# A change to a kernel

A Trainium2 kernel in raw Bass. Each change is traced through the code before it is run; then its result is given, and at the end why.

## The inputs

The reference program's inputs, by name, type and shape:

~~~text
x: float32 [32, 64, 128]
ctx_1024: float32 [32, 64, 128]
g_xattn: float32 [1]
g_ffn: float32 [1]
L0_xattn_Wq: float32 [128, 128]
L0_xattn_bq: float32 [128]
L0_xattn_Wk: float32 [128, 128]
L0_xattn_bk: float32 [128]
L0_xattn_Wv: float32 [128, 128]
L0_xattn_bv: float32 [128]
L0_xattn_Wo: float32 [128, 128]
L0_xattn_bo: float32 [128]
L0_ffn_router_w: float32 [128, 8]
L0_ffn_expert_bias: float32 [8]
L0_ffn_w1: float32 [8, 128, 128]
L0_ffn_w2: float32 [8, 128, 128]
L0_ffn_w3: float32 [8, 128, 128]
L0_ffn_sw1: float32 [128, 128]
L0_ffn_sw2: float32 [128, 128]
L0_ffn_sw3: float32 [128, 128]
~~~

## The kernel

This version passes the check below. Parts that the changes do not touch are left out, as marked.

~~~python
from contextlib import ExitStack
import numpy as np
import concourse.bass as bass
from concourse import mybir
F32 = mybir.dt.float32
F32R = mybir.dt.float32r
I32 = mybir.dt.int32
ALU = mybir.AluOpType
ACT = mybir.ActivationFunctionType
AX_X = mybir.AxisListType.X
D = 128
HEADS, HD = 16, 8
SEQ = 64
CHUNK = 512
PAIRS = CHUNK // D
UNITS = 2 * PAIRS
UH = HEADS // 2
QUAD = 32
COLT = D // QUAD
EXPERTS = 8
ALL_E = EXPERTS + 1
EPS = 1e-5
# ... lines 23 to 30 stand in the diff
    c[:, C_ID:C_ID + D] = np.eye(D)
    c[p, C_EYE + p % QUAD] = 1.0
    for b in range(2):
        c[b * SEQ:b * SEQ + QUAD, C_NEG + b * SEQ:C_NEG + (b + 1) * SEQ] = -1.0
    den = c[:, C_DEN:C_DEN + 64].reshape(D, 2, 2, 2, HD)
    for b in range(2):
# ... lines 37 to 48 stand in the diff
    with ctx:
        def sb(name, shape, dt=F32):
            return ctx.enter_context(nc.sbuf_tensor(name, shape, dt))
        def bank(name):
# ... lines 53 to 72 stand in the diff
        bias_sum = sb("bias_sum", [D, D])
        bias_row = sb("bias_row", [D, D])
        ident = cst[:, C_ID:C_ID + D]
        eye = cst[:, C_EYE:C_EYE + QUAD]
        low = cst[:, C_LOW:C_LOW + 64]
        xc = sb("xc", [D, PAIRS, D])
        ctxT = sb("ctxT", [D, CHUNK])
        xn = sb("xn", [D, PAIRS, D])
        xnT = sb("xnT", [D, CHUNK])
        qT = sb("qT", [D, CHUNK])
        kT = sb("kT", [D, CHUNK])
        q_blk = sb("q_blk", [D, HEADS, CHUNK])
# ... lines 85 to 88 left out
        m_all = sb("m_all", [D, 16])
        m_exp = sb("m_exp", [D, 2, 512], F32R)
        P = sb("P", [D, 2, HEADS, SEQ])
        rden = sb("rden", [D, D])
# ... lines 93 to 99 stand in the diff
        cv = [sb(f"cv{n}", [D, PAIRS]) for n in range(2)]
        mean = [sb(f"mean{n}", [D, PAIRS]) for n in range(2)]
        neg_half = [sb(f"neg_half{n}", [D, PAIRS]) for n in range(2)]
# ... lines 103 to 107 left out
        lg = sb("lg", [D, PAIRS, EXPERTS])
        lmax = sb("lmax", [D, PAIRS])
        lexp = sb("lexp", [D, PAIRS, EXPERTS])
        lsum = sb("lsum", [D, PAIRS])
        score = sb("score", [D, PAIRS, EXPERTS])
        biased = sb("biased", [D, PAIRS, EXPERTS])
        above = sb("above", [D, PAIRS, EXPERTS, EXPERTS])
# ... lines 115 to 121 stand in the diff
        SC = [bank("SC0"), bank("SC1")]
        AV = bank("AV")
# ... lines 124 to 134 stand in the diff
        set_dve = sem("set_dve")
        tg_ready = sem("tg_ready")
        bias_mm = sem("bias_mm")
        bias_ready = sem("bias_ready")
# ... lines 139 to 145 left out
        k_mm = sem("k_mm")
        k_ready = sem("k_ready")
        v_mm = sem("v_mm")
        v_ready = sem("v_ready")
        q_mm = sem("q_mm")
        q_ready = sem("q_ready")
# ... lines 152 to 155 left out
        m_ready = sem("m_ready")
        mexp_ready = sem("mexp_ready")
        shift_mm = sem("shift_mm")
        p_ready = sem("p_ready")
        av_mm = sem("av_mm")
        rden_ready = sem("rden_ready")
        u_ready = sem("u_ready")
        wo_mm = sem("wo_mm")
# ... lines 164 to 170 stand in the diff
        lexp_ready = sem("lexp_ready")
        gate_step = sem("gate_step")
        a1_mm = sem("a1_mm")
        a3_mm = sem("a3_mm")
        th_ready = sem("th_ready")
        sl_ready = sem("sl_ready")
# ... lines 177 to 230 stand in the diff
            store(NCH - 2)
            store(NCH - 1)
            sp.wait_ge(acc_free, 16 * (NCH + 1))
# ... lines 234 to 246 stand in the diff
                at = NEWTON_STEPS * n
                for step in range(NEWTON):
                    wait(pool, s, at)
                    pool.tensor_tensor(t[:], y[:], y[:], ALU.mult).then_inc(s, 1)
                    pool.wait_ge(s, at + 1)
                    pool.tensor_tensor(t[:], t[:], v[:], ALU.mult).then_inc(s, 1)
                    pool.wait_ge(s, at + 2)
                    pool.tensor_tensor(t[:], t[:], three_halves[:], ALU.add).then_inc(s, 1)
                    pool.wait_ge(s, at + 3)
                    pool.tensor_tensor(y[:], y[:], t[:], ALU.mult).then_inc(s, 1)
                    at = at + 4
            def residual(n):
                pool.wait_ge(x_in, 16 * (n + 1))
# ... lines 260 to 296 stand in the diff
                    wait(act, av_mm, PAIRS * n + u // 2 - 1)
# ... lines 298 to 341 stand in the diff
                dve.bn_stats(st[k][:, t, :], src[:, t, :]).then_inc(ln_step[k], 1)
            def norm_seed(n, k):
                s, at = ln_step[k], LN_STEPS * n + PAIRS
                even, odd = st[k][:, :, 0:3], st[k][:, :, 3:6]
                dve.wait_ge(s, at)
                dve.tensor_tensor(dm[k][:], even[:, :, 1], odd[:, :, 1], ALU.subtract).then_inc(s, 1)
                dve.tensor_tensor(sm[k][:], even[:, :, 1], odd[:, :, 1], ALU.add).then_inc(s, 1)
                dve.tensor_tensor(cv[k][:], even[:, :, 2], odd[:, :, 2], ALU.add).then_inc(s, 1)
                dve.wait_ge(s, at + 1)
                dve.scalar_tensor_tensor(out=dm[k][:], in0=dm[k][:], scalar=0.25, in1=dm[k][:],
                                         op0=ALU.mult, op1=ALU.mult).then_inc(s, 1)
                dve.wait_ge(s, at + 2)
                dve.tensor_scalar(mean[k][:], sm[k][:], 0.5, None, ALU.mult).then_inc(s, 1)
                dve.wait_ge(s, at + 3)
                dve.tensor_scalar(cv[k][:], cv[k][:], 1.0 / D, EPS, ALU.mult, ALU.add).then_inc(s, 1)
                dve.wait_ge(s, at + 6)
                wait(dve, newton[k], NEWTON_STEPS * n)
                dve.tensor_tensor(var[k][:], cv[k][:], dm[k][:], ALU.add).then_inc(s, 1)
                dve.wait_ge(s, at + 7)
                dve.tensor_scalar(neg_half[k][:], var[k][:], -0.5, None, ALU.mult).then_inc(s, 1)
# ... lines 362 to 365 left out
                dve.tensor_scalar(rstd[k][:].bitcast(I32), half[k][:].bitcast(I32), -1.0, RSQRT_SEED,
                                  ALU.mult, ALU.add).then_inc(seeded[k], 1)
            def norm_apply(n, k, src, dst, done):
                dve.wait_ge(newton[k], NEWTON_STEPS * (n + 1))
                for t in range(PAIRS):
                    last = dve.tensor_scalar(dst[:, t, :], src[:, t, :], mean[k][:, t:t + 1], rstd[k][:, t:t + 1],
                                             ALU.subtract, ALU.mult)
                last.then_inc(done, 1)
            def x_stats(n):
                dve.wait_ge(x_in, 16 * (n + 1))
                for t in range(PAIRS):
                    norm_stats(n, 0, xc, t)
                norm_seed(n, 0)
# ... lines 379 to 387 stand in the diff
                        at = a * (QUAD + 2 * HD) + b * HD
                        last = dve.tensor_scalar(flat[:, :, at:at + HD], src[:, :, a, :],
                                                 cst[:, C_MASK + b:C_MASK + b + 1], None, ALU.mult)
                last.then_inc(v_ready, 1)
            def unit_max(n, u):
                at = UNITS * n + u
                dve.wait_ge(s_mm, at + 1)
                wait(dve, m_ready, at)
                dve.tensor_reduce(m_part[:], SC[u % 2][:].rearrange("p (k c) -> p k c", c=QUAD), AX_X, ALU.max,
                                  apply_transpose=True).then_inc(part_ready, 1)
                dve.wait_ge(part_ready, at + 1)
                for b in range(2):
                    last = dve.tensor_copy(m_other[b * SEQ:b * SEQ + QUAD, :],
                                           m_part[b * SEQ + QUAD:(b + 1) * SEQ, :])
                last.then_inc(other_ready, 1)
                dve.wait_ge(other_ready, at + 1)
                wait(dve, mexp_ready, at)
                dve.tensor_tensor(m_all[:], m_part[:], m_other[:], ALU.max).then_inc(m_ready, 1)
            def normalise(n, t):
                at = PAIRS * n + t
                dve.wait_ge(av_mm, at + 1)
                wait(dve, u_ready, at)
                dve.reciprocal(rden[:], AV[:, D:2 * D]).then_inc(rden_ready, 1)
                dve.wait_ge(rden_ready, at + 1)
                wait(dve, wo_mm, at)
                dve.tensor_tensor(U[:], AV[:, 0:D], rden[:], ALU.mult).then_inc(u_ready, 1)
            def residual(n, m, t):
                at = PAIRS * n + t
                dve.wait_ge(wo_mm, at + 1)
                if t == 0:
                    dve.wait_ge(xres_ready, n + 1)
                    wait(dve, x2n_ready, n)
                    if m is not None:
                        dve.wait_ge(acc_done, ALL_E * m + 1)
                dve.scalar_tensor_tensor(out=x2[:, t, :], in0=M1[:, t * D:(t + 1) * D], scalar=tg[:, 0:1],
                                         in1=xres[:, t, :], op0=ALU.mult, op1=ALU.add).then_inc(x2_ready, 1)
                dve.wait_ge(x2_ready, at + 1)
                norm_stats(n, 1, x2, t)
            def gates_of(n):
                s, at = gate_step, GATE_STEPS * n
                k = [0]
                def step(ins):
                    k[0] += 1
                    ins.then_inc(s, 1)
                    dve.wait_ge(s, at + k[0])
# ... lines 433 to 435 left out
                dve.tensor_copy(lg[:].rearrange("p t e -> p (t e)"), M1[:, 0:PAIRS * EXPERTS]).then_inc(lg_ready, 1)
                dve.wait_ge(lg_ready, n + 1)
                step(dve.tensor_reduce(lmax[:], lg[:], AX_X, ALU.max))
                dve.tensor_tensor(lg[:], lg[:], over(lmax), ALU.subtract).then_inc(ldiff_ready, 1)
                dve.wait_ge(lexp_ready, n + 1)
# ... lines 441 to 447 stand in the diff
                same = level[:].rearrange("p t e f -> p (t e) f")
                step(dve.tensor_tensor(above[:], other, by_expert(biased), ALU.is_gt))
                step(dve.tensor_tensor(level[:], other, by_expert(biased), ALU.is_ge))
                step(dve.tensor_tensor(level[:].rearrange("p t e f -> p t (e f)"),
                                       level[:].rearrange("p t e f -> p t (e f)"),
                                       low.unsqueeze(1).to_broadcast([D, PAIRS, EXPERTS * EXPERTS]), ALU.mult))
                step(dve.tensor_tensor(pairwise, pairwise, same, ALU.max))
                step(dve.tensor_reduce(rank[:].rearrange("p t e -> p (t e)"), pairwise, AX_X, ALU.add))
                step(dve.scalar_tensor_tensor(out=rank[:], in0=rank[:], scalar=1.5, in1=score[:],
                                              op0=ALU.is_lt, op1=ALU.mult))
                step(dve.tensor_scalar(gate[:], rank[:], tg[:, 1:2], None, ALU.mult))
# ... lines 459 to 480 stand in the diff
                    dve.wait_ge(acc_free, 16 * (n + 1))
                else:
# ... lines 483 to 572 stand in the diff
                    tok = slice(t * D + b * SEQ, t * D + (b + 1) * SEQ)
                    last = pe.matmul(SC[u % 2][b * SEQ:(b + 1) * SEQ, :], kT[:, tok], q_blk[:, hs:hs + UH, tok],
                                     start=True, stop=False, skip_group_check=True)
                last.then_inc(s_mm, 1)
            def shift(n, u):
                pe.wait_ge(mexp_ready, UNITS * n + u + 1)
                pe.matmul(SC[u % 2][:], negr[:], m_exp[:, u % 2, :], start=False, stop=True,
                          skip_group_check=True).then_inc(shift_mm, 1)
            def attention(n, t):
                pe.wait_ge(p_ready, UNITS * n + 2 * t + 2)
                pe.wait_ge(v_ready, n + 1)
                wait(pe, u_ready, PAIRS * n + t)
                for r in range(2):
                    for a in range(2):
                        for j in range(COLT):
                            hd = 4 * j + 2 * r + a
                            pe.matmul(AV[j * QUAD:(j + 1) * QUAD, r * SEQ:(r + 1) * SEQ], v_w[:, t, hd, :],
                                      P[:, t % 2, hd, :], start=(a == 0), stop=(a == 1), skip_group_check=True)
                for a in range(2):
                    for j in range(COLT):
                        den = cst[:, C_DEN + a * QUAD:C_DEN + (a + 1) * QUAD]
                        last = pe.matmul(AV[j * QUAD:(j + 1) * QUAD, D:2 * D], den,
                                         P[:, t % 2, 4 * j + a:4 * j + a + 3:2, :], start=(a == 0), stop=(a == 1),
                                         skip_group_check=True)
                last.then_inc(av_mm, 1)
            def project_out(n, t):
                at = PAIRS * n + t
                pe.wait_ge(u_ready, at + 1)
                if t == 0:
                    wait(pe, lg_ready, n)
                else:
                    pe.wait_ge(x2_ready, at)
                for r in range(2):
                    for b in range(2):
                        last = pe.matmul(M1[b * SEQ:(b + 1) * SEQ, t * D:(t + 1) * D], U[:, r * SEQ:(r + 1) * SEQ],
                                         wob[:, r, b, :], start=(r == 0), stop=(r == 1), skip_group_check=True)
                last.then_inc(wo_mm, 1)
            def turn_x2(n):
                pe.wait_ge(x2n_ready, n + 1)
                for t in range(PAIRS):
# ... lines 613 to 643 stand in the diff
                    if u:
                        shift(n, u - 1)
                    if m is not None:
                        up3(m, u)
                        if u:
                            down(m, u - 1)
                    if u % 2 == 0 and u:
                        attention(n, u // 2 - 1)
# ... lines 652 to 694 stand in the diff
    import concourse.bacc as bacc
    from concourse.bass_utils import run_bass_kernel_spmd
    def arr(a):
        return np.ascontiguousarray(np.asarray(a))
    B, S, _ = x.shape
    woT = arr(L0_xattn_Wo).T
    wo_b = np.zeros((COLT, 2, 2, HD, 2, 2, D), woT.dtype)
# ... lines 702 to 718 stand in the diff
           for n, a in ins.items()}
    out = nc.dram_tensor("out_y", (B * S, D), F32, kind="ExternalOutput").ap()
    block_program(nc, **aps, out=out)
    r = run_bass_kernel_spmd(nc, [{"in_" + n: a for n, a in ins.items()}], core_ids=[0])
    return r.results[0]["out_y"].reshape(B, S, D)
~~~

## The check

Each version is built for the chip and then run in the instruction-level simulator with its race detector on. The run must end, and the outputs must be finite and agree with the reference within bounds. A version can fail by a data race, a semaphore race, a deadlock, NaN or inf, wrong values, a read of memory that it has not written, or a refusal by the build. The simulator fills memory that was never written with NaN and refuses most reads of bytes that still belong to an earlier tile.

## Change 1, to the kernel above

~~~diff
--- before.py
+++ after.py
@@ -23,8 +23,8 @@
 SCALE = float(HD) ** -0.5
 RSQRT_SEED = 1597463007.0
 NEWTON = 3
-C_ID, C_EYE, C_NEG, C_DEN, C_LOW, C_MASK = 0, 128, 160, 288, 352, 416
-C_ALL = 418
+C_ID, C_EYE, C_NEG, C_DEN, C_LOW, C_MASK, C_HEAD = 0, 128, 160, 288, 352, 416, 418
+C_ALL = 434
 def constants():
     c = np.zeros((D, C_ALL), np.float32)
     p = np.arange(D)
@@ -37,12 +37,12 @@
         for hh in range(2):
             den[b * SEQ:(b + 1) * SEQ, hh, hh, b, :] = 1.0
         c[b * SEQ:(b + 1) * SEQ, C_MASK + b] = 1.0
+    c[p, C_HEAD + p // HD] = 1.0
     low = c[:, C_LOW:C_LOW + 64].reshape(D, EXPERTS, EXPERTS)
     for e in range(EXPERTS):
         low[:, e, :e] = 1.0
     return c
-def block_program(nc, x, ctx_t, consts, wq_t, wk_t, wv_t, wo_t, wo_b, cols, bo, gates,
-                  router, ebias, w1, w2, w3, sw1, sw2, sw3, out):
+def block_program(nc, x, ctx_t, proj_w, rest_w, rows, w1, w2, w3, out):
     tokens = x.shape[0]
     NCH = tokens // CHUNK
     ctx = ExitStack()
@@ -53,20 +53,23 @@
             return ctx.enter_context(nc.psum_tensor(name, [D, 512], F32))
         def sem(name):
             return ctx.enter_context(nc.semaphore(name))
-        cst = sb("cst", [D, C_ALL])
-        wq = sb("wq", [D, D])
-        wk = sb("wk", [D, D])
-        wv = sb("wv", [D, D])
-        wo = sb("wo", [D, D])
-        wob = sb("wob", [D, 2, 2, D])
-        col = sb("col", [D, 3])
-        bo_row = sb("bo_row", [D, D])
-        gate_in = sb("gate_in", [D, 2])
-        rw = sb("rw", [D, EXPERTS])
-        eb = sb("eb", [D, EXPERTS])
+        proj_in = sb("proj_in", [D, proj_w.shape[1]])
+        wk, wv, wq = (proj_in[:, k * D:(k + 1) * D] for k in range(3))
+        col = proj_in[:, 3 * D:3 * D + 3]
+        rest_in = sb("rest_in", [D, rest_w.shape[1]])
+        cst = rest_in[:, 0:C_ALL]
+        wo = rest_in[:, C_ALL:C_ALL + D]
+        wob = rest_in[:, C_ALL + D:C_ALL + 5 * D].rearrange("p (a b n) -> p a b n", a=2, b=2)
+        rw = rest_in[:, C_ALL + 5 * D:C_ALL + 5 * D + EXPERTS]
+        rows_in = sb("rows_in", [D, rows.shape[0]])
+        bo_row = rows_in[:, 0:D]
+        eb = rows_in[:, D:D + EXPERTS]
+        gate_in = rows_in[:, D + EXPERTS:D + EXPERTS + 2]
         W1 = sb("W1", [D, ALL_E, D])
         W2 = sb("W2", [D, ALL_E, D])
         W3 = sb("W3", [D, ALL_E, D])
+        W1h, W1l, W3h, W3l = (sb(n, [D, ALL_E, D], F32R) for n in ("W1h", "W1l", "W3h", "W3l"))
+        rwh, rwl = sb("rwh", [D, EXPERTS], F32R), sb("rwl", [D, EXPERTS], F32R)
         negr = sb("negr", [D, D], F32R)
         tg = sb("tg", [D, 2])
         bv_rep = sb("bv_rep", [D, D])
@@ -93,7 +96,7 @@
         U = sb("U", [D, D])
         x2 = sb("x2", [D, PAIRS, D])
         x2n = sb("x2n", [D, PAIRS, D])
-        x2nT = sb("x2nT", [D, CHUNK])
+        x2h, x2l = sb("x2h", [D, CHUNK], F32R), sb("x2l", [D, CHUNK], F32R)
         st = [sb(f"st{n}", [D, PAIRS, 6]) for n in range(2)]
         dm = [sb(f"dm{n}", [D, PAIRS]) for n in range(2)]
         sm = [sb(f"sm{n}", [D, PAIRS]) for n in range(2)]
@@ -115,7 +118,7 @@
         level = sb("level", [D, PAIRS, EXPERTS, EXPERTS])
         rank = sb("rank", [D, PAIRS, EXPERTS])
         gate = sb("gate", [D, PAIRS, EXPERTS])
-        th = sb("th", [D, CHUNK])
+        th = sb("th", [D, 2, CHUNK])
         sl = sb("sl", [D, CHUNK])
         h = sb("h", [D, 2, CHUNK])
         acc = sb("acc", [D, PAIRS, D])
@@ -124,11 +127,17 @@
         M0 = bank("M0")
         M1 = bank("M1")
         A1, A3, Y = bank("A1"), bank("A3"), bank("Y")
-        base_in = sem("base_in")
-        moe_in = sem("moe_in")
+        A1s, A3s, Ys = (A1, SC[0]), (A3, SC[1]), (Y, AV)
+        proj_loaded = sem("proj_loaded")
+        rest_loaded = sem("rest_loaded")
+        up_in = sem("up_in")
+        down_in = sem("down_in")
+        split_hi = sem("split_hi")
+        split_lo = sem("split_lo")
         x_in = sem("x_in")
         ctx_in = sem("ctx_in")
-        qblk_in = sem("qblk_in")
+        q_low_ready = sem("q_low_ready")
+        q_high_ready = sem("q_high_ready")
         acc_free = sem("acc_free")
         set_pool = sem("set_pool")
         three_ready = sem("three_ready")
@@ -164,7 +173,8 @@
         x2_ready = sem("x2_ready")
         x2n_ready = sem("x2n_ready")
         x2T_mm = sem("x2T_mm")
-        x2T_ready = sem("x2T_ready")
+        x2h_ready = sem("x2h_ready")
+        x2l_ready = sem("x2l_ready")
         rt_mm = sem("rt_mm")
         lg_ready = sem("lg_ready")
         ldiff_ready = sem("ldiff_ready")
@@ -177,54 +187,50 @@
         h_ready = sem("h_ready")
         y_mm = sem("y_mm")
         acc_done = sem("acc_done")
-        BASE = 12 * 16
         LN_STEPS = PAIRS + 8
         NEWTON_STEPS = 4 * NEWTON
         GATE_STEPS = 12
-        QB = 16 * HEADS
         def wait(eng, s, value):
             if not isinstance(value, int) or value > 0:
                 eng.wait_ge(s, value)
+        def spread_on(eng, n, u):
+            eng.wait_ge(m_ready, UNITS * n + u + 1)
+            wait(eng, shift_mm, UNITS * n + u - 1)
+            eng.tensor_tensor(
+                m_exp[:, u % 2, :].rearrange("p (k c) -> p k c", c=QUAD),
+                eye.unsqueeze(1).to_broadcast([D, 16, QUAD]),
+                m_all[:, :].unsqueeze(2).to_broadcast([D, 16, QUAD]), ALU.mult)\
+                .then_inc(mexp_ready, 1)
         block = ctx.enter_context(nc.Block())
         @block.sync
         def _(sp):
-            def load_chunk(n):
+            def load_ctx(n):
                 wait(sp, v_mm, n)
                 sp.dma_start(ctxT[:], ctx_t[:, bass.ts(n, CHUNK)]).then_inc(ctx_in, 16)
+            def load_x(n):
                 wait(sp, xn_ready, n)
                 wait(sp, xres_ready, n)
                 sp.dma_start(xc[:], x[bass.ts(n, CHUNK), :].rearrange("(t p) d -> p t d", p=D))\
                     .then_inc(x_in, 16)
-            def spread_q(n):
-                sp.wait_ge(q_ready, n + 1)
-                for hd in range(HEADS):
-                    rows = slice(hd * HD, (hd + 1) * HD)
-                    sp.dma_start(q_blk[rows, hd, :], qT[rows, :]).then_inc(qblk_in, 16)
             def store(n):
                 sp.wait_ge(acc_done, ALL_E * (n + 1))
                 sp.dma_start(out[bass.ts(n, CHUNK), :].rearrange("(t p) d -> p t d", p=D), acc[:])\
                     .then_inc(acc_free, 16)
             sp.sem_inc(acc_free, 16)
-            load_chunk(0)
-            for dst, src in ((cst, consts), (wk, wk_t), (wv, wv_t), (col, cols), (wq, wq_t),
-                             (wo, wo_t), (rw, router)):
-                sp.dma_start(dst[:], src).then_inc(base_in, 16)
-            sp.dma_start(wob[:], wo_b.rearrange("p (a b n) -> p a b n", a=2, b=2)).then_inc(base_in, 16)
-            sp.dma_start(bo_row[:], bo.rearrange("(a n) -> a n", a=1).to_broadcast([D, D])).then_inc(base_in, 16)
-            sp.dma_start(eb[:], ebias.rearrange("(a n) -> a n", a=1).to_broadcast([D, EXPERTS])).then_inc(base_in, 16)
-            for g in range(2):
-                sp.dma_start(gate_in[:, g:g + 1], gates[g].rearrange("(a n) -> a n", a=1).to_broadcast([D, 1]))\
-                    .then_inc(base_in, 16)
-            sp.wait_ge(set_pool, 1)
-            spread_q(0)
-            load_chunk(1)
-            for dst, many, one in ((W1, w1, sw1), (W3, w3, sw3), (W2, w2, sw2)):
-                sp.dma_start(dst[:, 0:EXPERTS, :], many.rearrange("e p n -> p e n")).then_inc(moe_in, 16)
-                sp.dma_start(dst[:, EXPERTS, :], one).then_inc(moe_in, 16)
-            spread_q(1)
+            load_x(0)
+            sp.dma_start(proj_in[:], proj_w).then_inc(proj_loaded, 16)
+            load_ctx(0)
+            sp.dma_start(rest_in[:], rest_w).then_inc(rest_loaded, 16)
+            sp.dma_start(rows_in[:], rows.rearrange("(a n) -> a n", a=1).to_broadcast([D, rows.shape[0]]))\
+                .then_inc(rest_loaded, 16)
+            sp.dma_start(W1[:].rearrange("p e n -> p (e n)"), w1).then_inc(up_in, 16)
+            sp.dma_start(W3[:].rearrange("p e n -> p (e n)"), w3).then_inc(up_in, 16)
+            sp.dma_start(W2[:].rearrange("p e n -> p (e n)"), w2).then_inc(down_in, 16)
+            load_ctx(1)
+            load_x(1)
             def body(n):
-                load_chunk(n + 2)
-                spread_q(n + 2)
+                load_ctx(n + 2)
+                load_x(n + 2)
                 store(n)
             with sp.Fori(0, NCH - 2) as n:
                 body(n)
@@ -234,13 +240,7 @@
         @block.gpsimd
         def _(pool):
             def spread_max(n, u):
-                pool.wait_ge(m_ready, UNITS * n + u + 1)
-                wait(pool, shift_mm, UNITS * n + u - 1)
-                pool.tensor_tensor(
-                    m_exp[:, u % 2, :].rearrange("p (k c) -> p k c", c=QUAD),
-                    eye.unsqueeze(1).to_broadcast([D, 16, QUAD]),
-                    m_all[:, :].unsqueeze(2).to_broadcast([D, 16, QUAD]), ALU.mult)\
-                    .then_inc(mexp_ready, 1)
+                spread_on(pool, n, u)
             def rsqrt_steps(n, k):
                 y, v, t, s = rstd[k], neg_half[k], nwt[k], newton[k]
                 pool.wait_ge(seeded[k], n + 1)
@@ -260,37 +260,45 @@
                 wait(pool, x2_ready, PAIRS * n)
                 pool.tensor_tensor(xres[:], xc[:], bias_row[:, :].unsqueeze(1).to_broadcast([D, PAIRS, D]),
                                    ALU.add).then_inc(xres_ready, 1)
-            def attend(n, project_next):
+            def attend(n, project_next, spread=True):
                 for u in range(UNITS):
-                    spread_max(n, u)
-                    if project_next and u == 5:
+                    if spread:
+                        spread_max(n, u)
+                    if project_next and u == 4:
                         rsqrt_steps(n + 1, 0)
                 if project_next:
                     residual(n + 1)
                 rsqrt_steps(n, 1)
             pool.memset(three_halves[:], 1.5).then_inc(three_ready, 1)
-            pool.memset(q_blk[:], 0.0).then_inc(set_pool, 1)
             pool.memset(v_w[:], 0.0).then_inc(set_pool, 1)
             pool.wait_ge(three_ready, 1)
             rsqrt_steps(0, 0)
             pool.wait_ge(bias_ready, 2)
             residual(0)
-            attend(0, True)
+            attend(0, True, spread=False)
             with pool.Fori(0, NCH - 2) as n:
                 attend(n + 1, True)
             attend(NCH - 1, False)
         @block.scalar
         def _(act):
-            def keys_out(n):
+            def keys_out(n, bank=M0):
                 act.wait_ge(k_mm, n + 1)
-                act.activation(kT[:], M0[:], ACT.Identity, bias=col[:, 1:2]).then_inc(k_ready, 1)
+                act.activation(kT[:], bank[:], ACT.Identity, bias=col[:, 1:2]).then_inc(k_ready, 1)
             def xT_out(n):
                 act.wait_ge(xT_mm, n + 1)
                 act.activation(xnT[:], M0[:], ACT.Copy).then_inc(xT_ready, 1)
             def queries_out(n):
                 act.wait_ge(q_mm, n + 1)
-                wait(act, qblk_in, QB * n)
+                wait(act, q_high_ready, n)
                 act.activation(qT[:], M0[:], ACT.Identity, bias=col[:, 0:1]).then_inc(q_ready, 1)
+            def spread_q(n, first, count):
+                act.wait_ge(q_ready, n + 1)
+                for hd in range(first, first + count):
+                    last = act.activation(q_blk[:, hd, :], qT[:], ACT.Copy, scale=cst[:, C_HEAD + hd:C_HEAD + hd + 1])
+                if first + count == UH:
+                    last.then_inc(q_low_ready, 1)
+                if first + count == HEADS:
+                    last.then_inc(q_high_ready, 1)
             def probs(n, u):
                 act.wait_ge(shift_mm, UNITS * n + u + 1)
                 if u % 2 == 0:
@@ -298,44 +306,56 @@
                 half_heads = P[:, (u // 2) % 2, (u % 2) * UH:(u % 2 + 1) * UH, :]
                 act.activation(half_heads.rearrange("p a b -> p (a b)"), SC[u % 2][:], ACT.Exp, scale=SCALE)\
                     .then_inc(p_ready, 1)
-            def tanh_half(n, e):
+            def tanh_half(n, e, k=0):
                 act.wait_ge(a1_mm, ALL_E * n + e + 1)
-                act.activation(th[:], A1[:], ACT.Tanh, scale=0.5).then_inc(th_ready, 1)
+                act.activation(th[:, k, :], A1s[k][:], ACT.Tanh, scale=0.5).then_inc(th_ready, 1)
             def x2T_out(n):
                 act.wait_ge(x2T_mm, n + 1)
-                act.activation(x2nT[:], M1[:], ACT.Copy).then_inc(x2T_ready, 1)
+                act.activation(x2h[:], M1[:], ACT.Copy).then_inc(x2h_ready, 1)
             def router_exp(n):
                 act.wait_ge(ldiff_ready, n + 1)
                 act.activation(lexp[:], lg[:], ACT.Exp).then_inc(lexp_ready, 1)
-            def project(n):
-                keys_out(n)
-                xT_out(n)
-                queries_out(n)
             def attend(n, m, project_next):
-                for u in range(UNITS):
+                for u in range(UNITS - 1):
                     if m is not None:
                         tanh_half(m, u)
                     if u:
                         probs(n, u - 1)
                 if project_next:
+                    xT_out(n + 1)
+                probs(n, UNITS - 2)
+                if project_next:
+                    queries_out(n + 1)
+                    spread_q(n + 1, 0, 2)
+                probs(n, UNITS - 1)
+                if m is not None:
+                    tanh_half(m, EXPERTS - 1)
+                if project_next:
                     keys_out(n + 1)
-                probs(n, UNITS - 1)
+                    spread_q(n + 1, 2, 4)
                 if m is not None:
                     tanh_half(m, EXPERTS)
                 if project_next:
-                    xT_out(n + 1)
-                    queries_out(n + 1)
+                    spread_q(n + 1, 6, 2)
+                    spread_q(n + 1, UH, UH)
                 x2T_out(n)
                 router_exp(n)
-            act.wait_ge(base_in, BASE)
-            act.activation(tg[:], gate_in[:], ACT.Tanh).then_inc(tg_ready, 1)
-            project(0)
+            act.wait_ge(proj_loaded, 16)
+            keys_out(0, A1)
+            xT_out(0)
+            queries_out(0)
+            act.wait_ge(rest_loaded, 32)
+            spread_q(0, UH, UH)
+            act.activation(tg[:], gate_in, ACT.Tanh).then_inc(tg_ready, 1)
+            act.wait_ge(up_in, 32)
+            for part, src in ((W1h, W1), (W3h, W3)):
+                act.activation(part[:], src[:], ACT.Copy).then_inc(split_hi, 1)
             attend(0, None, True)
             with act.Fori(0, NCH - 2) as n:
                 attend(n + 1, n, True)
             attend(NCH - 1, NCH - 2, False)
             for e in range(ALL_E):
-                tanh_half(NCH - 1, e)
+                tanh_half(NCH - 1, e, e % 2)
         @block.vector
         def _(dve):
             def norm_stats(n, k, src, t):
@@ -379,9 +399,9 @@
             def x_norm(n):
                 wait(dve, xT_mm, n)
                 norm_apply(n, 0, xc, xn, xn_ready)
-            def values_out(n):
+            def values_out(n, bank=M0):
                 dve.wait_ge(v_mm, n + 1)
-                src = M0[:].rearrange("p (k a d) -> p k a d", a=2, d=HD)
+                src = bank[:].rearrange("p (k a d) -> p k a d", a=2, d=HD)
                 for b in range(2):
                     flat = v_w[:].rearrange("p t (k a) c -> p (t k) (a c)", a=2)
                     for a in range(2):
@@ -441,7 +461,7 @@
                 step(dve.tensor_reduce(lsum[:], lexp[:], AX_X, ALU.add))
                 step(dve.reciprocal(lsum[:], lsum[:]))
                 step(dve.tensor_tensor(score[:], lexp[:], over(lsum), ALU.mult))
-                step(dve.tensor_tensor(biased[:], score[:], eb[:, :].unsqueeze(1).to_broadcast([D, PAIRS, EXPERTS]),
+                step(dve.tensor_tensor(biased[:], score[:], eb.unsqueeze(1).to_broadcast([D, PAIRS, EXPERTS]),
                                        ALU.add))
                 other = biased[:].unsqueeze(2).to_broadcast([D, PAIRS, EXPERTS, EXPERTS])
                 pairwise = above[:].rearrange("p t e f -> p (t e) f")
@@ -459,22 +479,25 @@
                 assert k[0] == GATE_STEPS
             def by_expert(a):
                 return a[:].unsqueeze(3).to_broadcast([D, PAIRS, EXPERTS, EXPERTS])
-            def silu(n, e):
+            def x2_low(n):
+                dve.wait_ge(x2h_ready, n + 1)
+                dve.tensor_tensor(x2l[:], M1[:], x2h[:].bitcast(F32), ALU.subtract).then_inc(x2l_ready, 1)
+            def silu(n, e, k=0):
                 at = ALL_E * n + e
                 dve.wait_ge(th_ready, at + 1)
                 if e:
                     dve.wait_ge(h_ready, at)
-                dve.scalar_tensor_tensor(out=sl[:], in0=th[:], scalar=1.0, in1=A1[:], op0=ALU.add, op1=ALU.mult)\
+                dve.scalar_tensor_tensor(out=sl[:], in0=th[:, k, :], scalar=1.0, in1=A1s[k][:], op0=ALU.add, op1=ALU.mult)\
                     .then_inc(sl_ready, 1)
-            def hidden(n, e):
+            def hidden(n, e, k=0):
                 at = ALL_E * n + e
                 dve.wait_ge(a3_mm, at + 1)
                 dve.wait_ge(sl_ready, at + 1)
                 if e > 1:
                     dve.wait_ge(y_mm, at - 1)
-                dve.scalar_tensor_tensor(out=h[:, e % 2, :], in0=A3[:], scalar=0.5, in1=sl[:],
+                dve.scalar_tensor_tensor(out=h[:, e % 2, :], in0=A3s[k][:], scalar=0.5, in1=sl[:],
                                          op0=ALU.mult, op1=ALU.mult).then_inc(h_ready, 1)
-            def accumulate(n, e):
+            def accumulate(n, e, k=0):
                 at = ALL_E * n + e
                 dve.wait_ge(y_mm, at + 1)
                 if e == 0:
@@ -483,90 +506,117 @@
                     dve.wait_ge(acc_done, at)
                 for t in range(PAIRS):
                     weight = gate[:, t, e:e + 1] if e < EXPERTS else tg[:, 1:2]
-                    last = dve.scalar_tensor_tensor(out=acc[:, t, :], in0=Y[:, t * D:(t + 1) * D], scalar=weight,
+                    last = dve.scalar_tensor_tensor(out=acc[:, t, :], in0=Ys[k][:, t * D:(t + 1) * D], scalar=weight,
                                                     in1=(acc if e else x2)[:, t, :], op0=ALU.mult, op1=ALU.add)
                 last.then_inc(acc_done, 1)
-            def attend(n, m, project_next):
-                for u in range(UNITS):
+            def attend(n, m, project_next, spread=False):
+                for u in range(UNITS - 1):
                     unit_max(n, u)
+                    if spread:
+                        spread_on(dve, n, u)
                     if m is not None:
                         silu(m, u)
                         hidden(m, u)
                         if u:
                             accumulate(m, u - 1)
-                    if project_next and u == 4:
+                    if project_next and u == 3:
                         x_stats(n + 1)
                     if u % 2 == 0 and u:
                         normalise(n, u // 2 - 1)
                     if u % 2 and u > 1:
                         residual(n, m, u // 2 - 1)
-                    if project_next and u == 7:
+                    if project_next and u == 5:
                         x_norm(n + 1)
+                unit_max(n, UNITS - 1)
+                if spread:
+                    spread_on(dve, n, UNITS - 1)
+                if m is not None:
+                    accumulate(m, EXPERTS - 2)
+                    silu(m, EXPERTS - 1)
+                residual(n, m, PAIRS - 2)
+                if m is not None:
+                    hidden(m, EXPERTS - 1)
+                normalise(n, PAIRS - 1)
+                if project_next:
+                    values_out(n + 1)
                 if m is not None:
                     silu(m, EXPERTS)
-                    accumulate(m, EXPERTS - 1)
-                normalise(n, PAIRS - 1)
-                if m is not None:
-                    hidden(m, EXPERTS)
-                if project_next:
-                    values_out(n + 1)
                 residual(n, m, PAIRS - 1)
                 norm_seed(n, 1)
+                if m is not None:
+                    accumulate(m, EXPERTS - 1)
+                    hidden(m, EXPERTS)
                 wait(dve, x2T_mm, n)
+                norm_apply(n, 1, x2, x2n, x2n_ready)
                 if m is not None:
                     accumulate(m, EXPERTS)
-                norm_apply(n, 1, x2, x2n, x2n_ready)
+                x2_low(n)
                 gates_of(n)
             dve.memset(m_other[:], 0.0).then_inc(set_dve, 1)
-            dve.wait_ge(base_in, BASE)
+            dve.memset(bv_rep[:], 0.0).then_inc(set_dve, 1)
+            x_stats(0)
+            dve.wait_ge(proj_loaded, 16)
+            dve.wait_ge(set_dve, 2)
+            dve.tensor_scalar(bv_rep[:], bv_rep[:], col[:, 2:3], None, ALU.add).then_inc(set_dve, 1)
+            dve.wait_ge(rest_loaded, 32)
             dve.tensor_copy(negr[:], cst[:, C_NEG:C_NEG + D]).then_inc(set_dve, 1)
-            dve.memset(bv_rep[:], 0.0).then_inc(set_dve, 1)
-            dve.wait_ge(set_dve, 3)
-            dve.tensor_scalar(bv_rep[:], bv_rep[:], col[:, 2:3], None, ALU.add).then_inc(set_dve, 1)
-            x_stats(0)
+            dve.tensor_copy(rwh[:], rw).then_inc(set_dve, 1)
+            x_norm(0)
+            dve.wait_ge(set_pool, 1)
+            values_out(0, A3)
+            dve.wait_ge(set_dve, 5)
+            dve.tensor_tensor(rwl[:], rw, rwh[:].bitcast(F32), ALU.subtract).then_inc(split_lo, 1)
             dve.wait_ge(bias_mm, 1)
-            dve.tensor_tensor(bias_sum[:], M1[:, 0:D], bo_row[:], ALU.add).then_inc(bias_ready, 1)
+            dve.tensor_tensor(bias_sum[:], M1[:, 0:D], bo_row, ALU.add).then_inc(bias_ready, 1)
+            dve.wait_ge(q_ready, 1)
+            for hd in range(UH):
+                last = dve.tensor_scalar(q_blk[:, hd, :], qT[:], cst[:, C_HEAD + hd:C_HEAD + hd + 1], None, ALU.mult)
+            last.then_inc(q_low_ready, 1)
             dve.wait_ge(bias_ready, 1)
             dve.wait_ge(tg_ready, 1)
             dve.tensor_scalar(bias_row[:], bias_sum[:], tg[:, 0:1], None, ALU.mult).then_inc(bias_ready, 1)
-            x_norm(0)
-            dve.wait_ge(set_pool, 2)
-            values_out(0)
-            attend(0, None, True)
+            attend(0, None, True, spread=True)
+            dve.wait_ge(split_hi, 2)
+            for part, hi, src in ((W1l, W1h, W1), (W3l, W3h, W3)):
+                dve.tensor_tensor(part[:], src[:], hi[:].bitcast(F32), ALU.subtract).then_inc(split_lo, 1)
             with dve.Fori(0, NCH - 2) as n:
                 attend(n + 1, n, True)
             attend(NCH - 1, NCH - 2, False)
             for e in range(ALL_E):
-                silu(NCH - 1, e)
-                hidden(NCH - 1, e)
+                silu(NCH - 1, e, e % 2)
+                hidden(NCH - 1, e, e % 2)
                 if e:
-                    accumulate(NCH - 1, e - 1)
-            accumulate(NCH - 1, EXPERTS)
+                    accumulate(NCH - 1, e - 1, (e - 1) % 2)
+            accumulate(NCH - 1, EXPERTS, EXPERTS % 2)
         @block.tensor
         def _(pe):
-            def keys(n):
+            def keys(n, bank=M0):
                 pe.wait_ge(ctx_in, 16 * (n + 1))
-                wait(pe, q_ready, n)
-                pe.matmul(M0[:], wk[:], ctxT[:], start=True, stop=True).then_inc(k_mm, 1)
-            def values(n):
-                pe.wait_ge(k_ready, n + 1)
+                if bank is M0:
+                    pe.wait_ge(q_ready, n + 1)
+                pe.matmul(bank[:], wk, ctxT[:], start=True, stop=True).then_inc(k_mm, 1)
+            def values(n, bank=M0):
+                if bank is M0:
+                    pe.wait_ge(k_ready, n + 1)
                 for t in range(PAIRS):
-                    last = pe.matmul(M0[:, t * D:(t + 1) * D], ctxT[:, t * D:(t + 1) * D], wv[:],
+                    last = pe.matmul(bank[:, t * D:(t + 1) * D], ctxT[:, t * D:(t + 1) * D], wv,
                                      start=True, stop=True)
                 last.then_inc(v_mm, 1)
             def turn_x(n):
-                pe.wait_ge(v_ready, n + 1)
+                wait(pe, v_ready, n)
                 pe.wait_ge(xn_ready, n + 1)
                 for t in range(PAIRS):
                     last = pe.transpose(M0[:, t * D:(t + 1) * D], xn[:, t, :], ident)
                 last.then_inc(xT_mm, 1)
             def queries(n):
                 pe.wait_ge(xT_ready, n + 1)
-                pe.matmul(M0[:], wq[:], xnT[:], start=True, stop=True).then_inc(q_mm, 1)
+                pe.matmul(M0[:], wq, xnT[:], start=True, stop=True).then_inc(q_mm, 1)
             def scores(n, u):
                 if u == 0:
                     pe.wait_ge(k_ready, n + 1)
-                    pe.wait_ge(qblk_in, QB * (n + 1))
+                    pe.wait_ge(q_low_ready, n + 1)
+                if u == 1:
+                    pe.wait_ge(q_high_ready, n + 1)
                 wait(pe, p_ready, UNITS * n + u - 1)
                 t, hs = u // 2, (u % 2) * UH
                 for b in range(2):
@@ -613,31 +663,38 @@
                     last = pe.transpose(M1[:, t * D:(t + 1) * D], x2n[:, t, :], ident)
                 last.then_inc(x2T_mm, 1)
             def route(n):
-                pe.wait_ge(x2T_ready, n + 1)
+                pe.wait_ge(x2l_ready, n + 1)
                 for t in range(PAIRS):
-                    last = pe.matmul(M1[:, t * EXPERTS:(t + 1) * EXPERTS], x2nT[:, t * D:(t + 1) * D], rw[:],
-                                     start=True, stop=True)
+                    tok = slice(t * D, (t + 1) * D)
+                    dst = M1[:, t * EXPERTS:(t + 1) * EXPERTS]
+                    pe.matmul(dst, x2h[:, tok], rwh[:], start=True, stop=False)
+                    pe.matmul(dst, x2h[:, tok], rwl[:], start=False, stop=False)
+                    last = pe.matmul(dst, x2l[:, tok], rwh[:], start=False, stop=True)
                 last.then_inc(rt_mm, 1)
-            def up1(n, e):
+            def product(dst, hi, lo, xh, xl):
+                pe.matmul(dst, hi, xh, start=True, stop=False)
+                pe.matmul(dst, lo, xh, start=False, stop=False)
+                return pe.matmul(dst, hi, xl, start=False, stop=True)
+            def up1(n, e, k=0, behind=0):
                 if e == 0:
-                    pe.wait_ge(x2T_ready, n + 1)
-                if e:
-                    pe.wait_ge(sl_ready, ALL_E * n + e)
-                pe.matmul(A1[:], W1[:, e, :], x2nT[:], start=True, stop=True).then_inc(a1_mm, 1)
-            def up3(n, e):
-                if e:
-                    pe.wait_ge(h_ready, ALL_E * n + e)
-                pe.matmul(A3[:], W3[:, e, :], x2nT[:], start=True, stop=True).then_inc(a3_mm, 1)
-            def down(n, e):
+                    pe.wait_ge(x2l_ready, n + 1)
+                if e > behind:
+                    pe.wait_ge(sl_ready, ALL_E * n + e - behind)
+                product(A1s[k][:], W1h[:, e, :], W1l[:, e, :], x2h[:], x2l[:]).then_inc(a1_mm, 1)
+            def up3(n, e, k=0, behind=0):
+                if e > behind:
+                    pe.wait_ge(h_ready, ALL_E * n + e - behind)
+                product(A3s[k][:], W3h[:, e, :], W3l[:, e, :], x2h[:], x2l[:]).then_inc(a3_mm, 1)
+            def down(n, e, k=0, behind=0):
                 pe.wait_ge(h_ready, ALL_E * n + e + 1)
-                if e:
-                    pe.wait_ge(acc_done, ALL_E * n + e)
+                if e > behind:
+                    pe.wait_ge(acc_done, ALL_E * n + e - behind)
                 for t in range(PAIRS):
-                    last = pe.matmul(Y[:, t * D:(t + 1) * D], h[:, e % 2, t * D:(t + 1) * D], W2[:, e, :],
+                    last = pe.matmul(Ys[k][:, t * D:(t + 1) * D], h[:, e % 2, t * D:(t + 1) * D], W2[:, e, :],
                                      start=True, stop=True)
                 last.then_inc(y_mm, 1)
             def attend(n, m, project_next):
-                for u in range(UNITS):
+                for u in range(UNITS - 1):
                     scores(n, u)
                     if m is not None:
                         up1(m, u)
@@ -652,43 +709,57 @@
                     if u % 2 and u > 1:
                         project_out(n, u // 2 - 1)
                 if project_next:
+                    turn_x(n + 1)
+                scores(n, UNITS - 1)
+                shift(n, UNITS - 2)
+                if project_next:
+                    queries(n + 1)
+                if m is not None:
+                    down(m, EXPERTS - 2)
+                shift(n, UNITS - 1)
+                if m is not None:
+                    up1(m, EXPERTS - 1)
+                project_out(n, PAIRS - 2)
+                if project_next:
                     keys(n + 1)
-                shift(n, UNITS - 1)
+                if m is not None:
+                    up3(m, EXPERTS - 1)
+                attention(n, PAIRS - 1)
+                if project_next:
+                    values(n + 1)
                 if m is not None:
                     up1(m, EXPERTS)
+                project_out(n, PAIRS - 1)
+                if m is not None:
                     down(m, EXPERTS - 1)
-                attention(n, PAIRS - 1)
-                if m is not None:
                     up3(m, EXPERTS)
-                if project_next:
-                    values(n + 1)
-                    turn_x(n + 1)
-                project_out(n, PAIRS - 1)
-                if project_next:
-                    queries(n + 1)
+                turn_x2(n)
                 if m is not None:
                     down(m, EXPERTS)
-                turn_x2(n)
                 route(n)
-            pe.wait_ge(base_in, BASE)
-            pe.wait_ge(set_dve, 4)
-            pe.matmul(M1[:, 0:D], bv_rep[:], wo[:], start=True, stop=True).then_inc(bias_mm, 1)
-            keys(0)
-            values(0)
+            pe.wait_ge(proj_loaded, 16)
+            keys(0, A1)
+            values(0, A3)
+            pe.wait_ge(rest_loaded, 32)
             turn_x(0)
+            pe.wait_ge(set_dve, 3)
+            pe.matmul(M1[:, 0:D], bv_rep[:], wo, start=True, stop=True).then_inc(bias_mm, 1)
             queries(0)
+            pe.wait_ge(set_dve, 5)
+            pe.wait_ge(split_lo, 1)
             pe.wait_ge(bias_ready, 1)
             attend(0, None, True)
-            pe.wait_ge(moe_in, 6 * 16)
+            pe.wait_ge(down_in, 16)
+            pe.wait_ge(split_lo, 3)
             with pe.Fori(0, NCH - 2) as n:
                 attend(n + 1, n, True)
             attend(NCH - 1, NCH - 2, False)
             for e in range(ALL_E):
-                up1(NCH - 1, e)
-                up3(NCH - 1, e)
+                up1(NCH - 1, e, e % 2, 1)
+                up3(NCH - 1, e, e % 2, 1)
                 if e:
-                    down(NCH - 1, e - 1)
-            down(NCH - 1, EXPERTS)
+                    down(NCH - 1, e - 1, (e - 1) % 2, 1)
+            down(NCH - 1, EXPERTS, EXPERTS % 2, 1)
 def kernel(x, ctx_1024, g_xattn, g_ffn, L0_xattn_Wq, L0_xattn_bq, L0_xattn_Wk, L0_xattn_bk, L0_xattn_Wv,
            L0_xattn_bv, L0_xattn_Wo, L0_xattn_bo, L0_ffn_router_w, L0_ffn_expert_bias, L0_ffn_w1, L0_ffn_w2,
            L0_ffn_w3, L0_ffn_sw1, L0_ffn_sw2, L0_ffn_sw3):
@@ -702,17 +773,20 @@
     by_head = woT.reshape(COLT, 2, 2, HD, D)
     for b in range(2):
         wo_b[:, :, b, :, :, b, :] = by_head.transpose(0, 2, 3, 1, 4)
+    def side_by_side(routed, shared):
+        both = np.concatenate([arr(routed), arr(shared)[None]], axis=0)
+        return arr(both.transpose(1, 0, 2)).reshape(D, ALL_E * D)
     ins = {
         "x": arr(x).reshape(B * S, D),
         "ctx_t": arr(arr(ctx_1024).reshape(B * S, D).T),
-        "consts": constants(),
-        "wq_t": arr(arr(L0_xattn_Wq).T), "wk_t": arr(arr(L0_xattn_Wk).T), "wv_t": arr(arr(L0_xattn_Wv).T),
-        "wo_t": arr(woT), "wo_b": wo_b.reshape(D, 4 * D),
-        "cols": arr(np.stack([arr(L0_xattn_bq), arr(L0_xattn_bk), arr(L0_xattn_bv)], axis=1)),
-        "bo": arr(L0_xattn_bo), "gates": arr(np.stack([arr(g_xattn), arr(g_ffn)])),
-        "router": arr(L0_ffn_router_w), "ebias": arr(L0_ffn_expert_bias),
-        "w1": arr(L0_ffn_w1), "w2": arr(L0_ffn_w2), "w3": arr(L0_ffn_w3),
-        "sw1": arr(L0_ffn_sw1), "sw2": arr(L0_ffn_sw2), "sw3": arr(L0_ffn_sw3),
+        "proj_w": arr(np.concatenate([arr(L0_xattn_Wk).T, arr(L0_xattn_Wv).T, arr(L0_xattn_Wq).T,
+                                      np.stack([arr(L0_xattn_bq), arr(L0_xattn_bk), arr(L0_xattn_bv)], axis=1)],
+                                     axis=1)),
+        "rest_w": arr(np.concatenate([constants(), woT, wo_b.reshape(D, 4 * D), arr(L0_ffn_router_w)], axis=1)),
+        "rows": arr(np.concatenate([arr(L0_xattn_bo), arr(L0_ffn_expert_bias), arr(g_xattn), arr(g_ffn)])),
+        "w1": side_by_side(L0_ffn_w1, L0_ffn_sw1),
+        "w2": side_by_side(L0_ffn_w2, L0_ffn_sw2),
+        "w3": side_by_side(L0_ffn_w3, L0_ffn_sw3),
     }
     nc = bacc.Bacc("TRN2", target_bir_lowering=False, num_devices=1)
     aps = {n: nc.dram_tensor("in_" + n, a.shape, mybir.dt.from_np(a.dtype), kind="ExternalInput").ap()
~~~

### Trace

1. The diff, in order.
- Constants: `C_HEAD` = 418, `C_ALL` = 434, with a one-hot column per head.
- Inputs: packed into `proj_in`, `rest_in`, `rows_in`. New F32R pairs `W1h/W1l`, `W3h/W3l`, `rwh/rwl`, `x2h/x2l`. `th` becomes two slots.
- Banks: `A1s`, `A3s`, `Ys` alias `SC[0]`, `SC[1]`, `AV` for the tail.
- Semaphores: `base_in`, `moe_in`, `qblk_in`, `x2T_ready` give way to per-load, split, `q_low/q_high_ready` and `x2h/x2l_ready`.
- SP: loads split into `load_ctx` and `load_x`, `spread_q` gone.
- Pool: no `q_blk` memset, no chunk-0 spread, Newton at u 4.
- ACT: `q_blk` by scaled copies, last units reordered.
- DVE: chunk-0 `spread_on`, low parts, reordered tail.
- PE: M0 order becomes x, q, k, v; three-term products.
- Host: packing.

2. Packing. `proj_w` is Wk, Wv, Wq, three biases = 387 columns; the slices `wk, wv, wq` and `col` at 384:387 agree. `rest_w` is 434+128+512+8 = 1082 columns, matching cst, wo, wob, rw. `rows` is 128+8+2, and `gate_in` starts at 136. `side_by_side` puts routed then shared expert at index 8. Indices agree. The four new weight tensors add 18 KiB per partition; the printed tensors stay far below 208 KiB.

3. Who writes `q_blk` now that its zero memset is gone? `act.activation(q_blk[:, hd, :], qT[:], ACT.Copy, scale=cst[:, C_HEAD...])` writes all 128 partitions and zeros other heads through the mask. Chunk 0: DVE writes heads 0..7, ACT 8..15. Later: (0,2), (2,4), (6,2), (8,8). Sums 2, 6, 8, 16, so `q_low_ready` fires at 8 and `q_high_ready` at 16, once per chunk. ACT is strict FIFO, so the last increment covers the earlier copies. PE waits low at u=0 and high at u=1, before its first odd unit. All written.

4. Can `spread_q(n+1, 0, 2)` overwrite heads that chunk n still reads? It follows `probs(n, 6)`, which waits `shift_mm` 8n+7. PE issues `scores(n, 7)` before `shift(n, 6)`, and the Trainium skill states that matmuls complete in program order. All scores of n are finished. `kT` is rewritten after `probs(n, 7)`, likewise safe.

5. `qT` reuse: `queries_out(1)` waits only `q_high_ready` 1, while DVE reads `qT` for the low heads. It also waits `q_mm` 2; `queries(1)` stands behind `scores(0, 0)`, which waited `q_low_ready` 1. The chain closes that read.

6. M0. In chunk 0 keys use A1 and values A3, so M0 starts with `turn_x(0)`. Then `queries` waits `xT_ready`, `keys(n+1)` waits `q_ready` n+2, `values` waits `k_ready`, and the next `turn_x` waits `v_ready`. For `turn_x(1)` v_ready 1 concerns A3 only; M0's reader `queries_out(0)` is covered by step 5's low wait. A1 and A3 get their next writes in `attend(1, 0)`, behind `k_ready` 1 and `v_ready` 1.

7. Prologue deadlock? DVE `x_norm(0)` needs Pool's Newton, needing `seeded` from `x_stats(0)`, which comes first. `values_out(0, A3)` needs PE values, issued before `turn_x(0)`. `bias_mm` follows `turn_x(0)`, whose `xn_ready` is already given. PE then does `queries(0)`, ACT gives `q_ready`, DVE proceeds. `set_dve` counts memset 1, memset 2, bv_rep 3, negr 4, rwh 5, all on DVE's FIFO; waits 2, 3, 5 mean the named writes. Pool's `set_pool` now reaches 1 and 1 is awaited.

8. Two engines increment `mexp_ready`: DVE 1..8, Pool from 9. Could Pool's arrive early? Pool's first spread waits `m_ready` 9, and `unit_max(1, 0)` waits `mexp_ready` 8 before it. DVE's eight have landed. `q_low_ready` hands from DVE to ACT through step 5's chain. No ambiguous wait.

9. Middle chunk's last units. PE: turn_x, scores 7, shift 6, queries, down 6, shift 7, up1 7, project 2, keys, up3 7, attention 3, values, up1 8, project 3, down 7, up3 8, turn_x2, down 8, route. DVE `x_norm(n+1)` at u 5 uses seed from u 3 and Pool Newton after spread 4, so turn_x is fed. ACT: xT_out, probs 6, queries_out, probs 7, tanh 7, keys_out, tanh 8. DVE: max 7, accumulate 6, silu 7, residual 2, hidden 7, normalise 3, values_out, silu 8, residual 3, accumulate 7, hidden 8, norm_apply, accumulate 8. `down(7)` needs acc_done 7, from accumulate 6; `up1(8)` needs sl_ready 8, from silu 7; `down(8)` needs acc_done 8 and h_ready 9, both before the accumulate that awaits it. Each wait points backwards: no cycle.

10. Does `values_out(n+1)` overwrite `v_w` under attention 3? It follows `normalise(n, 3)`, which waits that `av_mm`. Closed.

11. SP: `load_ctx(n+2)` waits v_mm n+2, given in `attend(n)`; `load_x(n+2)` waits xres_ready n+2, at the end of the same attend. `store(0)` waits acc_done 9 in `attend(1)`, ahead of `accumulate(1, 0)`, which waits acc_free 32. Each shared load count is awaited in full (32 for rest and up).

12. `x2h` and `x2l`. x2T_out waits `x2T_mm`, after up1 8 and up3 8 on PE, so old readers are done. `x2_low` subtracts after `x2h_ready`; `route` and `up1` wait `x2l_ready`. M1 is read by ACT, then DVE, in sequence. Only one PSUM input, legal. The dropped term is lo times lo, negligible. `rwl` and the weight lows wait on their high parts; PE waits `split_lo` 1, then 3, and W2 through `down_in`.

13. Tail. e=1 writes SC0 and SC1 with no wait: p_ready 8 was awaited by attention 3, so both are free; AV was read by normalise 3, behind `u_ready`. e=2 on A1 waits sl_ready +1 (silu 0), A3 waits h_ready +1, and `down` of 2 waits acc_done +1 (accumulate 0). e=8 waits seven beyond base for silu 6's bank. `th[:, k]` is rewritten only after up1(e), hence after silu(e-2). `h` keeps its `y_mm` wait. Closed.

14. Remaining risk lies in a builder rule on F32R with eight columns, of which nothing printed gives a refusal. The riskiest access is the early `q_blk` rewrite, closed by `probs(n, UNITS - 2)` waiting on a shift behind the last scores. A pass is forecast.

Verdict before the run: it passes the check (chance of passing: 83 in 100).

### Result

The version passed the check.

## Why change 1 passed

A near version failed with a semaphore race:

~~~text
SemaphoreRace: Activation (I-421) waits for semaphore $102 moe_in >= 32, which can be met by SP (I-58) (incremented it to 16), SP (I-59) (incremented it to 32) and also by SP (I-59) (incremented it to 32), SP (I-60) (incremented it to 48): on hardware the wait may pass after either.
~~~

From that version to this one:

~~~diff
--- before.py
+++ after.py
@@ -131,5 +131,6 @@
         proj_loaded = sem("proj_loaded")
         rest_loaded = sem("rest_loaded")
-        moe_in = sem("moe_in")
+        up_in = sem("up_in")
+        down_in = sem("down_in")
         split_hi = sem("split_hi")
         split_lo = sem("split_lo")
@@ -223,6 +224,7 @@
             sp.dma_start(rows_in[:], rows.rearrange("(a n) -> a n", a=1).to_broadcast([D, rows.shape[0]]))\
                 .then_inc(rest_loaded, 16)
-            for dst, src in ((W1, w1), (W3, w3), (W2, w2)):
-                sp.dma_start(dst[:].rearrange("p e n -> p (e n)"), src).then_inc(moe_in, 16)
+            sp.dma_start(W1[:].rearrange("p e n -> p (e n)"), w1).then_inc(up_in, 16)
+            sp.dma_start(W3[:].rearrange("p e n -> p (e n)"), w3).then_inc(up_in, 16)
+            sp.dma_start(W2[:].rearrange("p e n -> p (e n)"), w2).then_inc(down_in, 16)
             load_ctx(1)
             load_x(1)
@@ -346,5 +348,5 @@
             spread_q(0, UH, UH)
             act.activation(tg[:], gate_in, ACT.Tanh).then_inc(tg_ready, 1)
-            act.wait_ge(moe_in, 32)
+            act.wait_ge(up_in, 32)
             for part, src in ((W1h, W1), (W3h, W3)):
                 act.activation(part[:], src[:], ACT.Copy).then_inc(split_hi, 1)
@@ -748,5 +750,5 @@
             pe.wait_ge(bias_ready, 1)
             attend(0, None, True)
-            pe.wait_ge(moe_in, 48)
+            pe.wait_ge(down_in, 16)
             pe.wait_ge(split_lo, 3)
             with pe.Fori(0, NCH - 2) as n:
~~~

The easiest place to break was the ACT prologue, which starts splitting W1 and W3 while W2 may still be loading. ACT waits `act.wait_ge(up_in, 32)`, and only the W1 and W3 loads increment `up_in`, 16 each, so 32 is its full count. W2 has its own semaphore, awaited by PE with `pe.wait_ge(down_in, 16)`.

The near version put all three loads on `moe_in` and waited for 32 of 48. Its message says that the wait can be met by SP (I-58) and SP (I-59), and also by SP (I-59) and SP (I-60). By the order of the old loop these are likely the W1, W3 and W2 loads. ACT could then have read W1 before it had landed.

The rule is in the message and on a skill page: DMA completion is not FIFO per issuing engine, and increments of DMAs in flight that share a semaphore can fill a partial count. `rest_loaded` also takes two loads, but ACT, DVE and PE each wait for its full 32.

The other new risk, the early rewrite of `q_blk`, is held by `probs(n, UNITS - 2)`: its `shift_mm` comes from a shift that PE issues after the chunk's last scores.

The trace in hindsight. The forecast was right. Step 11 decided it for the loads: "Each shared load count is awaited in full (32 for rest and up)". It gave this one sentence and did not name the partial wait that a common semaphore would bring. Steps 4 and 8 closed the `q_blk` rewrite and the change of engine on `mexp_ready`.

Step 13 is true in "e=8 waits seven beyond base for silu 6's bank". With `behind=1` and e = 8 the wait is base + 8 - 1 = base + 7, and `sl_ready` at base + 7 does mean silu 6; the count stands, so the bank is A1 and the words hold.

The pass settles step 14's doubt for the build: the F32R matmuls with eight columns were accepted. The chip was not run.

To carry over. When several DMA loads share a semaphore, check for every wait on it that each increment it does not count is ordered after the wait or after the increments it counts; where that does not hold, wait for the full count, or give a consumer that needs only some of the loads a semaphore that only those loads increment.
